# A change to a kernel

A Trainium2 kernel in Tile for eight cores. Each change is traced through the code before it is run; then its result is given, and at the end why.

## The inputs

From the reference program:

~~~python
kernel_name = 'mk_adaln_d1_jaxref_r8_7fcaa9'
~~~

The reference program's inputs, by name, type and shape, before any split over the cores:

~~~text
L0_attn_x: bfloat16 [8, 256, 256]
L0_attn_W_qkv: bfloat16 [8192, 256]
L0_attn_W_z: bfloat16 [4096, 256]
L0_attn_W_b: bfloat16 [32, 256]
L0_attn_W_a: bfloat16 [32, 256]
L0_attn_conv_w: bfloat16 [8192, 4]
L0_attn_dt_bias: bfloat16 [32]
L0_attn_A_log: bfloat16 [32]
L0_attn_norm_w: bfloat16 [128]
L0_attn_W_out: bfloat16 [256, 4096]
L0_ffn_w_gate: bfloat16 [256, 1024]
L0_ffn_w_up: bfloat16 [256, 1024]
L0_ffn_w_down: bfloat16 [1024, 256]
L0_c: bfloat16 [8, 256]
L0_wmod: bfloat16 [256, 1536]
~~~

## The kernel

This version passes the check below.

~~~python
import math
import concourse.bass as bass
from concourse import mybir
BF = mybir.dt.bfloat16
F32 = mybir.dt.float32
OP = mybir.AluOpType
AF = mybir.ActivationFunctionType
AX = mybir.AxisListType
GROUPS = [list(range(8))]
MESH = ("core_a", "core_b", "hbm")
B, T, C = 8, 256, 256
LN_SHIFT = 40.0
def input_shard_spec():
    return {
        "L0_attn_W_z": (MESH, None),
        "L0_attn_W_b": (MESH, None),
        "L0_attn_W_a": (MESH, None),
        "L0_attn_dt_bias": (MESH,),
        "L0_attn_A_log": (MESH,),
        "L0_attn_W_out": (None, MESH),
    }
def kernel(tc, ins, outs):
    nc = tc.nc
    out = outs[0]
    V, S, G, PE, SP = nc.vector, nc.scalar, nc.gpsimd, nc.tensor, nc.sync
    pid = nc.sync.partition_id()
    x_in = ins["L0_attn_x"]
    wqkv_in = ins["L0_attn_W_qkv"]
    conv_in = ins["L0_attn_conv_w"]
    with (
        tc.tile_pool(name="const", bufs=1) as cp,
        tc.tile_pool(name="work", bufs=2) as wk,
        tc.tile_pool(name="inv", bufs=2) as w1,
        tc.tile_pool(name="keep", bufs=8) as kp,
        tc.tile_pool(name="psa", bufs=2, space=bass.MemoryType.PSUM) as ppa,
        tc.tile_pool(name="psb", bufs=2, space=bass.MemoryType.PSUM) as ppb,
        tc.tile_pool(name="psc", bufs=2, space=bass.MemoryType.PSUM) as ppc,
        tc.tile_pool(name="psd", bufs=2, space=bass.MemoryType.PSUM) as ppd,
        tc.tile_pool(name="dram", bufs=1, space=bass.MemoryType.DRAM) as dp,
    ):
        raw_cm = tc.tile_pool(name="raw", bufs=1)
        rw = raw_cm.__enter__()
        pools = {"a": ppa, "b": ppb, "c": ppc, "d": ppd}
        turn = {}
        def bank(q):
            turn[q] = turn.get(q, -1) + 1
            return q[turn[q] % len(q)]
        def ps(name, q="abcd"):
            q = bank(q)
            return pools[q].tile([128, 512], F32, name=name, tag="ps" + q)
        def order(later, earlier):
            tc.add_manual_dep(later.ins, earlier.ins.name,
                              mybir.DependencyInfo(mybir.DependencyClass.NoSync, mybir.DependencyReason.DATA),
                              reason="table order")
        def psb(name, q="abcd"):
            q = bank(q)
            return pools[q].tile([128, 1024], BF, name=name, tag="ps" + q)
        x_sb = rw.tile([128, 16, C], BF, name="x_sb")
        c8 = rw.tile([8, C], BF, name="c8")
        SP.dma_start(out=c8[:], in_=ins["L0_c"][:])
        for b in range(0, B, 2):
            SP.dma_start(out=x_sb[:, 2 * b:2 * b + 4, :], in_=x_in[b:b + 2].rearrange("b (n p) c -> p (b n) c", p=128))
        wmod = rw.tile([128, 2, 1536], BF, name="wmod")
        wmod_v = ins["L0_wmod"].rearrange("(k p) f -> p k f", p=128)
        S.dma_start(out=wmod[:, :, 0:512], in_=wmod_v[:, :, 0:512])
        wba8 = rw.tile([8, C], BF, name="wba8")
        S.dma_start(out=wba8[0:4], in_=ins["L0_attn_W_b"][:])
        S.dma_start(out=wba8[4:8], in_=ins["L0_attn_W_a"][:])
        S.dma_start(out=wmod[:, :, 512:1536], in_=wmod_v[:, :, 512:1536])
        wraw = rw.tile([128, 8, C], BF, name="wraw")
        convw = rw.tile([128, 8, 4], BF, name="convw")
        for base, n, t0 in ((0, 256, 0), (2048, 256, 2), (4096, 512, 4)):
            SP.dma_start(out=wraw[:, t0:t0 + n // 128, :],
                         in_=wqkv_in[bass.ds(pid * n + base, n), :].rearrange("(n p) c -> p n c", p=128))
            SP.dma_start(out=convw[:, t0:t0 + n // 128, :],
                         in_=conv_in[bass.ds(pid * n + base, n), :].rearrange("(n p) c -> p n c", p=128))
        dtb = cp.tile([128, 4], BF, name="dtb")
        alog = cp.tile([128, 4], BF, name="alog")
        SP.dma_start(out=dtb[:], in_=ins["L0_attn_dt_bias"][:].partition_broadcast(128))
        SP.dma_start(out=alog[:], in_=ins["L0_attn_A_log"][:].partition_broadcast(128))
        wzraw = rw.tile([128, 4, C], BF, name="wzraw")
        SP.dma_start(out=wzraw[:], in_=ins["L0_attn_W_z"].rearrange("(n p) c -> p n c", p=128))
        woraw = rw.tile([128, 2, 512], BF, name="woraw")
        SP.dma_start(out=woraw[:], in_=ins["L0_attn_W_out"].rearrange("(n p) d -> p n d", p=128))
        normw = rw.tile([128, 1], BF, name="normw")
        SP.dma_start(out=normw[:], in_=ins["L0_attn_norm_w"][:].rearrange("(p o) -> p o", o=1))
        x_own = cp.tile([128, 2, C], BF, name="x_own")
        for b in range(B):
            SP.dma_start(out=x_own[(b % 4) * 32:(b % 4) * 32 + 32, b // 4, :], in_=x_in[b, bass.ds(pid * 32, 32), :])
        ident = cp.tile([128, 128], BF, name="ident")
        G.memset(ident[:], 0.0)
        G.affine_select(out=ident[:], in_=ident[:], pattern=[[-1, 128]], compare_op=OP.not_equal, fill=1.0,
                        base=0, channel_multiplier=1)
        half_shift = cp.tile([128, 2], F32, name="half_shift")
        G.memset(half_shift[:, 0:1], -0.5 * LN_SHIFT * math.log(2.0))
        G.memset(half_shift[:, 1:2], 0.5 * LN_SHIFT * math.log(2.0))
        ones_bf = cp.tile([128, 1], BF, name="ones_bf")
        G.memset(ones_bf[:], 1.0)
        ones_f = cp.tile([128, 128], F32, name="ones_f")
        G.memset(ones_f[:], 1.0)
        utri = cp.tile([128, 128], F32, name="utri")
        G.affine_select(out=utri[:], in_=ones_f[:], pattern=[[1, 128]], compare_op=OP.is_ge, fill=0.0,
                        base=0, channel_multiplier=-1)
        onehot = rw.tile([8, 2, 128], F32, name="onehot")
        G.memset(onehot[:], 1.0)
        for p in range(2):
            G.affine_select(out=onehot[:, p, :], in_=onehot[:, p, :], pattern=[[1, 128]], compare_op=OP.is_ge,
                            fill=0.0, base=128 * p, channel_multiplier=-32)
            G.affine_select(out=onehot[:, p, :], in_=onehot[:, p, :], pattern=[[-1, 128]], compare_op=OP.is_ge,
                            fill=0.0, base=31 - 128 * p, channel_multiplier=32)
        two_i = cp.tile([128, 128], BF, name="two_i")
        G.memset(two_i[:], 0.0)
        G.affine_select(out=two_i[:], in_=two_i[:], pattern=[[-1, 128]], compare_op=OP.not_equal, fill=2.0,
                        base=0, channel_multiplier=1)
        two_ib = two_i[:].rearrange("p (o t) -> p o t", o=1).to_broadcast([128, 4, 128])
        neg = rw.tile([32, 386], F32, name="neg")
        G.memset(neg[:], -1e30)
        zero = cp.tile([128, 258], BF, name="zero")
        G.memset(zero[:], 0.0)
        NSYS, N, PITCH, MAT = 128, 16, 2064, 16512
        grow_d = dp.tile([32, 386], F32, name="grow_d")
        SP.dma_start(out=grow_d[:], in_=neg[:])
        sysm = [dp.tile([NSYS * PITCH], BF, name=f"sysm{i}") for i in range(4)]
        sysv = [dp.tile([NSYS * PITCH], BF, name=f"sysv{i}") for i in range(8)]
        def zero_fill(g):
            for t in sysv[2 * g:2 * g + 2]:
                SP.dma_start(out=t[:].rearrange("(p g f) -> p g f", p=128, f=258),
                             in_=zero[:].rearrange("p (o f) -> p o f", o=1).to_broadcast([128, 8, 258]))
        def blocks(t):
            return t[:].rearrange("(s x) -> s x", x=PITCH)[:, 0:N * 128].rearrange("s (a w) -> s a w", w=128)[:, :, 0:N]
        def mats(t, b):
            return t[:].rearrange("(m y) -> m y", y=MAT)[(b % 2) * 8:(b % 2) * 8 + 8, 0:16384].rearrange("m (r w) -> r m w", w=128)
        ptc = psb("ptc")
        for k in range(2):
            PE.transpose(ptc[:, k * 8:k * 8 + 8], c8[:, k * 128:(k + 1) * 128], ident[0:8, 0:8])
        wbaT = cp.tile([128, 2, 8], BF, name="wbaT")
        sc = rw.tile([128, 2, 8], F32, name="sc")
        c_f = rw.tile([128, 2, 8], F32, name="c_f")
        c_e = rw.tile([128, 2, 8], F32, name="c_e")
        V.tensor_copy(c_f[:].rearrange("p k b -> p (k b)"), ptc[:, 0:16])
        S.preload_act_table_set("natural_log_exp_and_others")
        S.activation(c_e[:], c_f[:], AF.Abs)
        S.activation(c_e[:], c_e[:], AF.Exp, scale=-1.0)
        V.scalar_tensor_tensor(sc[:], c_f[:], 0.0, c_e[:], OP.is_ge, OP.max)
        V.tensor_scalar(c_e[:], c_e[:], 1.0, None, OP.add)
        V.reciprocal(c_e[:], c_e[:])
        V.tensor_tensor(sc[:], sc[:], c_e[:], OP.mult)
        V.tensor_tensor(sc[:], sc[:], c_f[:], OP.mult)
        sc3 = rw.tile([128, 2, 8, 3], BF, name="sc3")
        res = rw.tile([128, 2, 8], F32, name="res")
        V.tensor_copy(sc3[:, :, :, 0], sc[:])
        V.tensor_tensor(res[:], sc[:], sc3[:, :, :, 0], OP.subtract)
        V.tensor_copy(sc3[:, :, :, 1], res[:])
        V.tensor_tensor(res[:], res[:], sc3[:, :, :, 1], OP.subtract)
        V.tensor_copy(sc3[:, :, :, 2], res[:])
        pm = ps("pm")
        for blk in range(12):
            for k in range(2):
                PE.matmul(pm[:, blk * 24:blk * 24 + 24], wmod[:, k, blk * 128:(blk + 1) * 128],
                          sc3[:, k, :, :].rearrange("p b j -> p (b j)"), start=(k == 0), stop=(k == 1))
        modT = cp.tile([128, 12, 8], F32, name="modT")
        for a0, a1 in ((0, 4), (4, 12)):
            V.tensor_reduce(modT[:, a0:a1].rearrange("p a b -> p (a b)"),
                            pm[:, a0 * 24:a1 * 24].rearrange("p (a j) -> p a j", j=3), axis=AX.X, op=OP.add)
            m0 = 2 if a0 == 0 else 8
            V.tensor_scalar(modT[:, m0:m0 + 2, :], modT[:, m0:m0 + 2, :], 1.0, None, OP.add)
        def clamp_gate(ap, shape):
            sg = rw.tile(shape, F32, name=f"sg{shape[0]}")
            V.tensor_scalar(sg[:], ap, 0.0, 2.0, OP.is_ge, OP.mult)
            V.scalar_tensor_tensor(ap, ap, -1.0, ap, OP.mult, OP.max)
            V.tensor_scalar(ap, ap, 0.25, None, OP.max)
            V.scalar_tensor_tensor(ap, sg[:], -1.0, ap, OP.add, OP.mult)
        hT = cp.tile([128, 2, B * T], BF, name="hT")
        mv = rw.tile([128, 16, 2], F32, name="mv")
        rstd = rw.tile([128, 16], F32, name="rstd")
        lnexp = []
        for b in range(B):
            for i in (2 * b, 2 * b + 1):
                st = rw.tile([128, 6], F32, name="st", bufs=8)
                V.bn_stats(st[:], x_sb[:, i, :])
                V.bn_aggr(mv[:, i, :], st[:])
            V.tensor_scalar(rstd[:, 2 * b:2 * b + 2], mv[:, 2 * b:2 * b + 2, 1], 1e-5, None, OP.add)
            S.activation(rstd[:, 2 * b:2 * b + 2], rstd[:, 2 * b:2 * b + 2], AF.Ln)
            lnexp.append(S.activation(rstd[:, 2 * b:2 * b + 2], rstd[:, 2 * b:2 * b + 2], AF.Exp, scale=-0.5))
            xn = rw.tile([128, 2, C], BF, name="xn", bufs=8)
            pt = psb("pth")
            for i in range(2):
                V.tensor_scalar(xn[:, i, :], x_sb[:, 2 * b + i, :], mv[:, 2 * b + i, 0:1], rstd[:, 2 * b + i:2 * b + i + 1],
                                OP.subtract, OP.mult)
                for k in range(2):
                    PE.transpose(pt[:, k * 256 + i * 128:k * 256 + (i + 1) * 128], xn[:, i, k * 128:(k + 1) * 128], ident[:])
            S.activation(hT[:, 0, b * T:(b + 1) * T], pt[:, 0:256], AF.Identity,
                         scale=modT[:, 2, b:b + 1], bias=modT[:, 0, b:b + 1])
            S.activation(hT[:, 1, b * T:(b + 1) * T], pt[:, 256:512], AF.Identity,
                         scale=modT[:, 3, b:b + 1], bias=modT[:, 1, b:b + 1])
        wT = cp.tile([128, 2, 1024], BF, name="wT")
        wzT = cp.tile([128, 2, 512], BF, name="wzT")
        for k in range(2):
            pt = psb("ptw")
            for n in range(8):
                PE.transpose(pt[:, n * 128:(n + 1) * 128], wraw[:, n, k * 128:(k + 1) * 128], ident[:])
            (V.tensor_copy if k == 0 else S.copy)(wT[:, k, :], pt[:])
        pt = psb("ptz")
        for k in range(2):
            for n in range(4):
                PE.transpose(pt[:, k * 512 + n * 128:k * 512 + (n + 1) * 128], wzraw[:, n, k * 128:(k + 1) * 128], ident[:])
        S.copy(wzT[:].rearrange("p k f -> p (k f)"), pt[:])
        wo = cp.tile([128, 4, C], BF, name="wo")
        pt = psb("pto")
        for h in range(4):
            for n in range(2):
                PE.transpose(pt[:, h * 256 + n * 128:h * 256 + (n + 1) * 128], woraw[:, n, h * 128:(h + 1) * 128], ident[:])
        nwf = cp.tile([128, 1], F32, name="nwf")
        V.tensor_copy(nwf[:], normw[:])
        V.tensor_scalar(wo[:].rearrange("p h c -> p (h c)"), pt[:], nwf[:], None, OP.mult)
        diag = cp.tile([128, 8, 4, 128], BF, name="diag")
        for n in range(8):
            G.affine_select(out=diag[:, n], in_=convw[:, n, :].rearrange("p (j o) -> p j o", o=1).to_broadcast([128, 4, 128]),
                            pattern=[[0, 4], [-1, 128]], compare_op=OP.is_equal, fill=0.0, base=0, channel_multiplier=1)
        ptb = psb("ptb")
        for k in range(2):
            PE.transpose(ptb[:, k * 8:k * 8 + 8], wba8[:, k * 128:(k + 1) * 128], ident[0:8, 0:8])
        V.tensor_copy(wbaT[:].rearrange("p k b -> p (k b)"), ptb[:, 0:16])
        clamp_gate(modT[:, 4:6, :], [128, 2, 8])
        pg = ps("pg")
        n = 0
        for j in range(3):
            for k in range(2):
                PE.matmul(pg[0:8, 0:256], sc3[:, k, :, j], wmod[:, k, 1280:1536], start=(n == 0), stop=(n == 5))
                n += 1
        gbrow = rw.tile([8, 256], F32, name="gbrow")
        V.tensor_copy(gbrow[:], pg[0:8, 0:256])
        clamp_gate(gbrow[:], [8, 256])
        gbt = cp.tile([128, 2, 256], F32, name="gbt")
        for p in range(2):
            pgb = ps("pgb")
            PE.matmul(pgb[:, 0:256], onehot[:, p, :], gbrow[:], start=True, stop=True)
            V.tensor_copy(gbt[:, p, :], pgb[:, 0:256])
        raw_cm.__exit__(None, None, None)
        p1_cm = tc.tile_pool(name="p1", bufs=2, reuse_waits="tile")
        p1 = p1_cm.__enter__()
        bias8 = cp.tile([128, 8], F32, name="bias8")
        G.memset(bias8[:], 0.0)
        V.tensor_copy(bias8[:, 4:8], dtb[:])
        colt = cp.tile([128, 16, 4], F32, name="colt")
        pba = ps("pba")
        for i in range(16):
            for k in range(2):
                PE.matmul(pba[:, i * 8:(i + 1) * 8], hT[:, k, i * 128:(i + 1) * 128], wbaT[:, k, :], start=(k == 0), stop=(k == 1))
        ba = cp.tile([128, 16, 8], F32, name="ba")
        V.tensor_tensor(ba[:], pba[:, 0:128].rearrange("p (i h) -> p i h", h=8),
                        bias8[:].rearrange("p (o h) -> p o h", o=1).to_broadcast([128, 16, 8]), OP.add)
        ab = cp.tile([128, 16, 8], F32, name="ab")
        S.activation(ab[:], ba[:], AF.Abs)
        S.activation(ab[:], ab[:], AF.Exp, scale=-1.0)
        S.activation(ab[:], ab[:], AF.Ln, bias=1.0)
        ea = cp.tile([128, 4], F32, name="ea")
        S.activation(ea[:], alog[:], AF.Exp)
        lnb = cp.tile([128, 16, 4], F32, name="lnb")
        V.scalar_tensor_tensor(lnb[:], ba[:, :, 0:4], 0.0, ab[:, :, 0:4], OP.min, OP.subtract)
        spl = cp.tile([128, 16, 4], F32, name="spl")
        V.scalar_tensor_tensor(spl[:], ba[:, :, 4:8], 0.0, ab[:, :, 4:8], OP.max, OP.add)
        ld = cp.tile([128, 16, 4], F32, name="ld")
        V.scalar_tensor_tensor(ld[:], spl[:], -1.0, ea[:].rearrange("p (o h) -> p o h", o=1).to_broadcast([128, 16, 4]),
                               OP.mult, OP.mult)
        ldp = cp.tile([128, 8, 2, 4], F32, name="ldp")
        G.memset(ldp[:], 0.0)
        ldv = ld[:].rearrange("p (b i) h -> p b i h", i=2)
        V.tensor_copy(ldp[:, :, 1, :], ldv[:, :, 0, :])
        ld2 = ld[:].rearrange("p i h -> p (i h)")
        ldp2 = ldp[:].rearrange("p b i h -> p (b i h)")
        pgc = ps("pgc")
        PE.matmul(pgc[:, 0:64], utri[:], ld2, start=True, stop=False)
        PE.matmul(pgc[:, 0:64], ones_f[:], ldp2, start=False, stop=True)
        V.tensor_tensor(colt[:], lnb[:], pgc[:, 0:64].rearrange("p (i h) -> p i h", h=4), OP.subtract)
        V.tensor_scalar(colt[:], colt[:], LN_SHIFT * math.log(2.0), None, OP.add)
        pgr = ps("pgr")
        ldr = cp.tile([128, 2, 2, 8, 4], F32, name="ldr")
        G.memset(ldr[:, 1, 0], 0.0)
        G.tensor_copy(ldr[:, 0], ld[:].rearrange("p (b i) h -> p i b h", i=2))
        G.tensor_copy(ldr[:, 1, 1], ldv[:, :, 0, :])
        PE.matmul(pgr[0:64, 0:128], ldr[:, 0].rearrange("p i b h -> p (i b h)"), utri[:], start=True, stop=False)
        PE.matmul(pgr[0:64, 0:128], ldr[:, 1].rearrange("p i b h -> p (i b h)"), ones_f[:], start=False, stop=True)
        grow = cp.tile([64, 128], F32, name="grow")
        V.tensor_copy(grow[:], pgr[0:64, 0:128])
        SP.dma_start(out=grow_d[:, 1:129], in_=grow[0:32])
        SP.dma_start(out=grow_d[:, 129:257], in_=grow[32:64])
        SP.dma_start(out=grow_d[:, 258:386], in_=grow[32:64])
        zs = cp.tile([128, 16, 512], BF, name="zs")
        def zgate(before):
            last = None
            for i in range(16):
                pz = ps("pz", "cd")
                for k in range(2):
                    PE.matmul(pz[:], hT[:, k, i * 128:(i + 1) * 128], wzT[:, k, :], start=(k == 0), stop=(k == 1))
                sl = S.activation(zs[:, i, :], pz[:], AF.Silu)
                for s_ in before:
                    order(sl, s_)
                silus.append(sl)
        silus = []
        tabled = []
        state = {}
        def phase1(b):
            q1 = "cd" if b < 4 and b % 2 else "ab"
            e = p1.tile([128, 4, 386], F32, name="e", bufs=3)
            SP.dma_start(out=e[:].rearrange("p h t -> p (h t)"),
                         in_=grow_d[b * 4:b * 4 + 4, :].rearrange("h t -> (h t)").partition_broadcast(128))
            qp = p1.tile([128, 8, 260], BF, name="qp")
            G.memset(qp[:, :, 0:4], 0.0)
            for n2 in range(4):
                pq = ps("pq", q1)
                for n in range(2):
                    for k in range(2):
                        ct = 2 * n2 + n
                        PE.matmul(pq[:, n * 256:(n + 1) * 256], wT[:, k, ct * 128:(ct + 1) * 128],
                                  hT[:, k, b * T:(b + 1) * T], start=(k == 0), stop=(k == 1))
                S.copy(qp[:, 2 * n2:2 * n2 + 2, 4:260], pq[:].rearrange("p (n t) -> p n t", n=2))
            qk = p1.tile([128, 4, 256], BF, name="qk")
            sq = p1.tile([128, 4, 256], BF, name="sq", bufs=1)
            for n2 in range(2):
                pc = ps("pc", q1)
                for n in range(2):
                    ct = 2 * n2 + n
                    for j in range(4):
                        PE.matmul(pc[:, n * 256:(n + 1) * 256], diag[:, ct, j, :], qp[:, ct, 1 + j:257 + j],
                                  start=(j == 0), stop=(j == 3))
                V.tensor_copy(qk[:, 2 * n2:2 * n2 + 2, :], pc[:].rearrange("p (n t) -> p n t", n=2))
                S.activation(sq[:, 2 * n2:2 * n2 + 2, :], pc[:].rearrange("p (n t) -> p n t", n=2), AF.Square)
            pn = ps("pn", q1)
            for i in range(2):
                for ct in range(4):
                    PE.matmul(pn[:, i * 4 + ct:i * 4 + ct + 1], sq[:, ct, i * 128:(i + 1) * 128], ones_bf[:],
                              start=True, stop=True)
            nrm = p1.tile([128, 2, 4], F32, name="nrm")
            V.tensor_scalar(nrm[:], pn[:, 0:8].rearrange("p (i n) -> p i n", n=4), 1e-24, None, OP.max)
            epsq = kp.tile([128, 2, 2], F32, name="epsq")
            V.tensor_scalar(epsq[:], nrm[:, :, 0:2], 1e-6, None, OP.mult)
            nk = p1.tile([128, 2, 2], F32, name="nk")
            lnn = p1.tile([128, 2, 2], F32, name="lnn")
            act_lnn = S.activation(lnn[:], nrm[:, :, 2:4], AF.Ln, scale=2.0 ** LN_SHIFT)
            act_nk = S.activation(nk[:], lnn[:], AF.Exp, scale=0.5, bias=half_shift[:, 0:1])
            col = p1.tile([128, 2, 2, 2], F32, name="col")
            for i in range(2):
                V.tensor_tensor(col[:, i], colt[:, 2 * b + i, :].rearrange("p (a c) -> p a c", c=2),
                                lnn[:, i, :].rearrange("p (a o) -> p a o", o=1).to_broadcast([128, 2, 2]), OP.subtract)
            r = kp.tile([128, 2, 512], BF, name="r")
            for i in range(2):
                pv = ps("pv", q1)
                for h in range(4):
                    for j in range(4):
                        PE.matmul(pv[:, h * 128:(h + 1) * 128], qp[:, 4 + h, 1 + j + i * 128:129 + j + i * 128],
                                  diag[:, 4 + h, j, :], start=(j == 0), stop=(j == 3))
                V.tensor_tensor(r[:, i, :].rearrange("p (a f) -> p a f", a=2), pv[:].rearrange("p (a f) -> p a f", a=2),
                                nk[:, i, :].rearrange("p (a o) -> p a o", o=1).to_broadcast([128, 2, 256]), OP.mult)
            kk0 = p1.tile([128, 2, 256], BF, name="kk0")
            qk0 = p1.tile([128, 2, 256], BF, name="qk0")
            kq1 = p1.tile([128, 2, 2, 128], BF, name="kq1")
            pk0, pq0, pk1 = ps("pk0", q1), ps("pq0", q1), ps("pk1", q1)
            for a in range(2):
                PE.matmul(pk0[:, a * 256:(a + 1) * 256], qk[:, 2 + a, 0:128], qk[:, 2 + a, :], start=True, stop=True)
                PE.matmul(pq0[:, a * 256:(a + 1) * 256], qk[:, 2 + a, 0:128], qk[:, a, :], start=True, stop=True)
                PE.matmul(pk1[:, a * 128:(a + 1) * 128], qk[:, 2 + a, 128:256], qk[:, 2 + a, 128:256], start=True, stop=True)
                PE.matmul(pk1[:, 256 + a * 128:256 + (a + 1) * 128], qk[:, 2 + a, 128:256], qk[:, a, 128:256], start=True, stop=True)
            S.copy(kk0[:].rearrange("p a t -> p (a t)"), pk0[:])
            S.copy(qk0[:].rearrange("p a t -> p (a t)"), pq0[:])
            S.copy(kq1[:].rearrange("p w a t -> p (w a t)"), pk1[:])
            def colb(i):
                return col[:, i].rearrange("p a c -> p (a c)").rearrange("p (h o) -> p h o", o=1).to_broadcast([128, 4, 128])
            G.tensor_tensor(e[:, :, 1:129], e[:, :, 1:129], colb(0), OP.add)
            G.tensor_tensor(e[:, :, 129:257], e[:, :, 129:257], colb(0), OP.add)
            G.tensor_tensor(e[:, :, 258:386], e[:, :, 258:386], colb(1), OP.add)
            for o in (1, 258):
                G.affine_select(out=e[:, :, o:o + 128], in_=e[:, :, o:o + 128], pattern=[[0, 4], [1, 128]],
                                compare_op=OP.is_ge, fill=-1e30, base=0, channel_multiplier=-1)
            d = p1.tile([128, 4, 386], BF, name="d")
            act_d = S.activation(d[:].rearrange("p h t -> p (h t)"), e[:].rearrange("p h t -> p (h t)"), AF.Exp)
            if silus:
                for a_ in (act_lnn, act_nk, act_d):
                    order(a_, back)
            else:
                tabled.extend((act_lnn, act_nk, act_d))
            at = kp.tile([128, 4, 384], BF, name="at")
            ptile = kp.tile([128, 4, 384], BF, name="ptile")
            for dst, src0, w, off in ((at, kk0, 0, 0), (ptile, qk0, 1, 1)):
                V.tensor_tensor(dst[:, :, 0:256].rearrange("p (a c) t -> p a c t", c=2),
                                src0[:].rearrange("p a (o t) -> p a o t", o=1).to_broadcast([128, 2, 2, 256]),
                                d[:, :, off:off + 256].rearrange("p (a c) t -> p a c t", c=2), OP.mult)
                V.tensor_tensor(dst[:, :, 256:384].rearrange("p (a c) t -> p a c t", c=2),
                                kq1[:, w].rearrange("p a (o t) -> p a o t", o=1).to_broadcast([128, 2, 2, 128]),
                                d[:, :, 257 + off:385 + off].rearrange("p (a c) t -> p a c t", c=2), OP.mult)
            sm = mats(sysm[b // 2], b)
            for i in range(2):
                o = i * 256
                SP.dma_start(out=sm[:, i * 4:(i + 1) * 4, :], in_=at[:, :, o:o + 128])
                G.affine_select(out=at[:, :, o:o + 128].rearrange("p h (q c) -> p h q c", c=N),
                                in_=at[:, :, o:o + 128].rearrange("p h (q c) -> p h q c", c=N),
                                pattern=[[0, 4], [N, 8], [0, N]], compare_op=OP.is_gt, fill=0.0, base=0, channel_multiplier=-1)
            state[b] = (at, ptile, r, epsq)
        def invert(g, E):
            m = w1.tile([128, N, N], BF, name="m")
            SP.dma_start(out=m[:], in_=blocks(sysm[g]))
            v = w1.tile([128, N, N], F32, name="v")
            G.memset(v[:], 0.0)
            G.affine_select(out=v[:], in_=v[:], pattern=[[1, N], [-1, N]], compare_op=OP.not_equal, fill=1.0,
                            base=0, channel_multiplier=0)
            for j in range(N - 1, 0, -1):
                tmp = w1.tile([128, N * N // 4], F32, name="tmp")
                tv = tmp[:, 0:j * (N - j)].rearrange("p (a c) -> p a c", c=N - j)
                E.tensor_tensor(tv, m[:, 0:j, j:j + 1].to_broadcast([128, j, N - j]),
                                v[:, j:j + 1, j:N].to_broadcast([128, j, N - j]), OP.mult)
                E.tensor_tensor(v[:, 0:j, j:N], v[:, 0:j, j:N], tv, OP.subtract)
            vb = w1.tile([128, 2, N, N], BF, name="vb")
            E.tensor_copy(vb[:, 0], v[:])
            E.tensor_copy(vb[:, 1], v[:].rearrange("p a c -> p c a"))
            for w in range(2):
                SP.dma_start(out=blocks(sysv[2 * g + w]), in_=vb[:, w])
        send = [kp.tile([128, 8, 2, 4, 32], BF, name="send", bufs=1), None]
        def phase2(b):
            at, ptile, r, epsq = state.pop(b)
            bt = wk.tile([128, 8, 128], BF, name="bt")
            bm = wk.tile([128, 8, 128], BF, name="bm")
            SP.dma_start(out=bt[:], in_=mats(sysv[b // 2 * 2], b))
            SP.dma_start(out=bm[:], in_=mats(sysv[b // 2 * 2 + 1], b))
            nq, sq_ = ("a", "b") if b % 2 else ("c", "d")
            def four(q, lhs, rhs):
                p = ps("p4", q)
                for h in range(4):
                    PE.matmul(p[:, h * 128:(h + 1) * 128], lhs(h), rhs(h), start=True, stop=True)
                return p
            def hcol(t, h):
                return t[:, h * 128:(h + 1) * 128]
            xts = []
            for i in range(2):
                def ad(h, i=i):
                    return at[:, h, i * 256:i * 256 + 128]
                def bmi(h, i=i):
                    return bm[:, i * 4 + h, :]
                def bti(h, i=i):
                    return bt[:, i * 4 + h, :]
                def evac(p, nm):
                    t = wk.tile([128, 512], BF, name=nm)
                    S.copy(t[:], p[:])
                    return t
                def plus(x, p, op, nm):
                    t = wk.tile([128, 512], BF, name=nm)
                    V.tensor_tensor(t[:], x, p[:], op)
                    return t
                def hc(t):
                    return lambda h: hcol(t, h)
                er = evac(four(nq, ad, bmi), "er")
                et = evac(four(nq, bmi, ad), "et")
                t1 = plus(bt[:, i * 4:(i + 1) * 4, :].rearrange("p h t -> p (h t)"), four(nq, hc(er), bti), OP.subtract, "t1")
                e2 = evac(four(nq, hc(et), hc(er)), "e2")
                e2t = evac(four(nq, hc(er), hc(et)), "e2t")
                t2 = plus(t1[:], four(nq, hc(e2), hc(t1)), OP.add, "t2")
                e4 = evac(four(nq, hc(e2t), hc(e2)), "e4")
                xt = plus(t2[:], four(nq, hc(e4), hc(t2)), OP.add, f"xt{i}")
                xts.append(xt)
            w = wk.tile([128, 2, 512], BF, name="w")
            pw = four(sq_, lambda h: hcol(xts[0], h), lambda h: hcol(r[:, 0], h))
            S.copy(w[:, 0, :], pw[:])
            px = four(sq_, lambda h: at[:, h, 128:256], lambda h: hcol(w[:, 0], h))
            r1 = wk.tile([128, 512], BF, name="r1")
            V.tensor_tensor(r1[:], r[:, 1, :], px[:], OP.subtract)
            pw = four(sq_, lambda h: hcol(xts[1], h), lambda h: hcol(r1, h))
            S.copy(w[:, 1, :], pw[:])
            og = wk.tile([128, 2, 512], BF, name="og")
            pT = psb("pT", sq_)
            for i in range(2):
                po = ps("pO", sq_)
                for h in range(4):
                    hs = slice(h * 128, (h + 1) * 128)
                    if i == 0:
                        PE.matmul(po[:, hs], ptile[:, h, 0:128], w[:, 0, hs], start=True, stop=True)
                    else:
                        PE.matmul(po[:, hs], ptile[:, h, 128:256], w[:, 0, hs], start=True, stop=False)
                        PE.matmul(po[:, hs], ptile[:, h, 256:384], w[:, 1, hs], start=False, stop=True)
                ms = wk.tile([128, 2, 2], F32, name="ms")
                junk = wk.tile([128, 128], BF, name="junk", bufs=1)
                for h in range(4):
                    S.activation(junk[:], po[:, h * 128:(h + 1) * 128], AF.Square,
                                 accum_out=ms[:].rearrange("p a c -> p (a c)")[:, h:h + 1])
                V.scalar_tensor_tensor(ms[:], ms[:], 1.0 / 128, epsq[:, i, :].rearrange("p (a o) -> p a o", o=1).to_broadcast([128, 2, 2]),
                                       OP.mult, OP.add)
                S.activation(ms[:], ms[:], AF.Ln, scale=2.0 ** LN_SHIFT)
                S.activation(ms[:], ms[:], AF.Exp, scale=-0.5, bias=half_shift[:, 1:2])
                for h in range(4):
                    hs = slice(h * 128, (h + 1) * 128)
                    V.scalar_tensor_tensor(og[:, i, hs], po[:, hs], ms[:].rearrange("p a c -> p (a c)")[:, h:h + 1],
                                           zs[:, 2 * b + i, hs], OP.mult, OP.mult)
                for h in range(4):
                    PE.transpose(pT[:, h * 256 + i * 128:h * 256 + (i + 1) * 128], og[:, i, h * 128:(h + 1) * 128], ident[:])
            ogT = wk.tile([128, 4, 256], BF, name="ogT")
            V.tensor_copy(ogT[:].rearrange("p h t -> p (h t)"), pT[:])
            pu = ps("pu", sq_)
            for cb in range(2):
                for h in range(4):
                    PE.matmul(pu[:, cb * 256:(cb + 1) * 256], wo[:, h, cb * 128:(cb + 1) * 128], ogT[:, h, :],
                              start=(h == 0), stop=(h == 3))
            for cb in range(2):
                S.mul(send[b // 4][:, :, cb, b % 4, :], pu[:, cb * 256:(cb + 1) * 256].rearrange("p (r t) -> p r t", r=8),
                      modT[:, 4 + cb, b:b + 1])
        recv = [None, None]
        def exchange(p):
            recv[p] = fp.tile([128, 8, 2, 4, 32], BF, name="recv", bufs=1)
            with tc.collective(replica_groups=GROUPS, shared_outs=[recv[p][:]], sems=1) as cc:
                (sem,) = cc.sems
                inc = cc.remote_dma_broadcast_einops(
                    recv[p][:].rearrange("p r a b t -> p r (a b t)"), send[p][:].rearrange("p r a b t -> p r (a b t)"),
                    remote_sem=sem, rearrange="R p S f -> S p R f")
                cc.wait_inc(sem, inc, acquire=[recv[p][:]])
        mine = [None, None]
        every = [None, None]
        def ffn(p):
            fq = "ac" if p == 0 else "abcd"
            mine[p] = fp.tile([128, C], BF, name="mine")
            every[p] = fp.tile([128, 8, C], BF, name="every")
            pa = ps("pxa", fq)
            for cb in range(2):
                for r_ in range(8):
                    PE.matmul(pa[:, cb * 128:(cb + 1) * 128], recv[p][:, r_, cb].rearrange("p b t -> p (b t)"), ident[:],
                              start=(r_ == 0), stop=(r_ == 7))
            x2 = fp.tile([128, C], F32, name="x2")
            V.tensor_tensor(x2[:], x_own[:, p, :], pa[:, 0:256], OP.add)
            st = fp.tile([128, 6], F32, name="st")
            mv2 = fp.tile([128, 2], F32, name="mv2")
            rs2 = fp.tile([128, 1], F32, name="rs2")
            V.bn_stats(st[:], x2[:])
            V.bn_aggr(mv2[:], st[:])
            V.tensor_scalar(rs2[:], mv2[:, 1:2], 1e-5, None, OP.add)
            S.activation(rs2[:], rs2[:], AF.Ln)
            S.activation(rs2[:], rs2[:], AF.Exp, scale=-0.5)
            xn2 = fp.tile([128, C], BF, name="xn2")
            V.tensor_scalar(xn2[:], x2[:], mv2[:, 0:1], rs2[:], OP.subtract, OP.mult)
            pt = psb("pt2", fq)
            for k in range(2):
                PE.transpose(pt[:, k * 128:(k + 1) * 128], xn2[:, k * 128:(k + 1) * 128], ident[:])
            h2f = fp.tile([128, 2, 4, 32], F32, name="h2f")
            h2 = fp.tile([128, 2, 4, 32], BF, name="h2")
            def mb(base):
                return modT[:, base:base + 2, 4 * p:4 * p + 4].rearrange("p k (b o) -> p k b o", o=1).to_broadcast([128, 2, 4, 32])
            V.tensor_tensor(h2f[:], pt[:, 0:256].rearrange("p (k b t) -> p k b t", k=2, b=4), mb(8), OP.mult)
            V.tensor_tensor(h2[:], h2f[:], mb(6), OP.add)
            h2v = h2[:].rearrange("p k b t -> p k (b t)")
            ha = fp.tile([128, 2, 4, 128], F32, name="ha")
            gs = fp.tile([128, 2, 512], F32, name="gs")
            hh = gs[:].rearrange("p k (r t) -> p k r t", r=4)
            for blk in range(2):
                pgt, pup = ps("pgt", fq), ps("pup", fq)
                for q in range(4):
                    for dst, wsrc in ((pgt, wg), (pup, wu)):
                        for k in range(2):
                            PE.matmul(dst[:, q * 128:(q + 1) * 128],
                                      wsrc[:, k, blk * 512:(blk + 1) * 512].rearrange("p (i r) -> p r i", r=4)[:, q, :],
                                      h2v[:, k, :], start=(k == 0), stop=(k == 1))
                if p == 1:
                    S.activation(gs[:, blk, :], pgt[:], AF.Silu)
                else:
                    g_ = gs[:, blk, :]
                    S.activation(g_, pgt[:], AF.Abs)
                    S.activation(g_, g_, AF.Exp, scale=-1.0)
                    S.activation(g_, g_, AF.Ln, bias=1.0)
                    V.scalar_tensor_tensor(g_, pgt[:], 0.0, g_, OP.min, OP.subtract)
                    S.activation(g_, g_, AF.Exp)
                    V.tensor_tensor(g_, g_, pgt[:], OP.mult)
                V.tensor_tensor(hh[:, blk].rearrange("p r t -> p (r t)"), gs[:, blk, :], pup[:], OP.mult)
                S.activation(ha[:, blk], hh[:, blk], AF.Abs)
            mx = fp.tile([128, 2, 2, 128], F32, name="mx")
            mn = fp.tile([128, 2, 2, 128], F32, name="mn")
            hp = ha[:].rearrange("p k (a c) t -> p k a c t", c=2)
            for blk in range(2):
                V.tensor_tensor(mx[:, blk], hp[:, blk, :, 0, :], hp[:, blk, :, 1, :], OP.max)
                V.tensor_tensor(mn[:, blk], hp[:, blk, :, 0, :], hp[:, blk, :, 1, :], OP.min)
            th = fp.tile([128, 2, 128], F32, name="th")
            t2 = fp.tile([128, 2, 128], F32, name="t2")
            V.tensor_tensor(th[:], mx[:, :, 0, :], mx[:, :, 1, :], OP.min)
            V.tensor_tensor(t2[:], mn[:, :, 0, :], mn[:, :, 1, :], OP.max)
            V.tensor_tensor(th[:], th[:], t2[:], OP.max)
            hs = fp.tile([128, 2, 4, 128], BF, name="hs")
            V.tensor_tensor(ha[:], ha[:], th[:].rearrange("p k (o t) -> p k o t", o=1).to_broadcast([128, 2, 4, 128]), OP.is_ge)
            V.tensor_tensor(hs[:], ha[:], hh, OP.mult)
            pd = ps("pd", fq)
            n_ = 0
            for blk in range(2):
                for q in range(4):
                    PE.matmul(pd[:, 0:256], hs[:, blk, q, :], wd[:, blk, q, :], start=(n_ == 0), stop=(n_ == 7))
                    n_ += 1
            yo = fp.tile([128, C], F32, name="yo")
            V.tensor_tensor(yo[:], gbt[:, p, :], pd[:, 0:256], OP.mult)
            V.tensor_tensor(mine[p][:], yo[:], x2[:], OP.add)
            with tc.collective(replica_groups=GROUPS, shared_outs=[every[p][:]], sems=1) as cc:
                (sem,) = cc.sems
                inc = cc.remote_dma_broadcast_einops(every[p][:], mine[p][:], remote_sem=sem, repeat="R p f -> S p R f")
                cc.wait_inc(sem, inc, acquire=[every[p][:]])
            for bl in range(4):
                SP.dma_start(out=out[4 * p + bl].rearrange("(r i) c -> i r c", r=8), in_=every[p][bl * 32:(bl + 1) * 32])
        zero_fill(0)
        zero_fill(1)
        for b in range(4):
            phase1(b)
            if b % 2:
                invert(b // 2, V)
        zgate(tabled)
        back = S.preload_act_table_set("natural_log_exp_and_others")
        for s_ in silus:
            order(back, s_)
        zero_fill(2)
        zero_fill(3)
        for b in range(4, 8):
            phase1(b)
            if b % 2:
                invert(b // 2, V)
        for b in range(4):
            phase2(b)
        p1_cm.__exit__(None, None, None)
        fp_cm = tc.tile_pool(name="ffn", bufs=1, reuse_waits="tile")
        fp = fp_cm.__enter__()
        wg = fp.tile([128, 2, 1024], BF, name="wg")
        SP.dma_start(out=wg[:], in_=ins["L0_ffn_w_gate"].rearrange("(k p) f -> p k f", p=128))
        wu = fp.tile([128, 2, 1024], BF, name="wu")
        SP.dma_start(out=wu[:], in_=ins["L0_ffn_w_up"].rearrange("(k p) f -> p k f", p=128))
        wd = fp.tile([128, 2, 4, C], BF, name="wd")
        SP.dma_start(out=wd[:], in_=ins["L0_ffn_w_down"].rearrange("(k p r) c -> p k r c", p=128, r=4))
        exchange(0)
        send[1] = kp.tile([128, 8, 2, 4, 32], BF, name="send", bufs=1)
        for b in range(4, 8):
            phase2(b)
        ffn(0)
        exchange(1)
        ffn(1)
        fp_cm.__exit__(None, None, None)
~~~

## The check

Each version is built for the chip and then run in the instruction-level simulator with its race detector on. The run must end, and the outputs must be finite and agree with the reference within bounds. A version can fail by a data race, a semaphore race, a deadlock, NaN or inf, wrong values, a read of memory that it has not written, or a refusal by the build. The simulator fills memory that was never written with NaN and refuses most reads of bytes that still belong to an earlier tile. Tile gives a tile its slot at its first write; tiles of one tag take their slots in the order in which the code first writes them, while other ready work may be reordered; a deadlock over slots is found when the kernel is built.

## Change 1, to the kernel above

~~~diff
--- before.py
+++ after.py
@@ -57,16 +57,15 @@
             return pools[q].tile([128, 1024], BF, name=name, tag="ps" + q)
         x_sb = rw.tile([128, 16, C], BF, name="x_sb")
         c8 = rw.tile([8, C], BF, name="c8")
+        S.preload_act_table_set("natural_log_exp_and_others")
         SP.dma_start(out=c8[:], in_=ins["L0_c"][:])
-        for b in range(0, B, 2):
-            SP.dma_start(out=x_sb[:, 2 * b:2 * b + 4, :], in_=x_in[b:b + 2].rearrange("b (n p) c -> p (b n) c", p=128))
+        for b0, b1 in ((0, 1), (1, 3), (3, 5), (5, 8)):
+            SP.dma_start(out=x_sb[:, 2 * b0:2 * b1, :], in_=x_in[b0:b1].rearrange("b (n p) c -> p (b n) c", p=128))
         wmod = rw.tile([128, 2, 1536], BF, name="wmod")
         wmod_v = ins["L0_wmod"].rearrange("(k p) f -> p k f", p=128)
         S.dma_start(out=wmod[:, :, 0:512], in_=wmod_v[:, :, 0:512])
+        S.dma_start(out=wmod[:, :, 512:1536], in_=wmod_v[:, :, 512:1536])
         wba8 = rw.tile([8, C], BF, name="wba8")
-        S.dma_start(out=wba8[0:4], in_=ins["L0_attn_W_b"][:])
-        S.dma_start(out=wba8[4:8], in_=ins["L0_attn_W_a"][:])
-        S.dma_start(out=wmod[:, :, 512:1536], in_=wmod_v[:, :, 512:1536])
         wraw = rw.tile([128, 8, C], BF, name="wraw")
         convw = rw.tile([128, 8, 4], BF, name="convw")
         for base, n, t0 in ((0, 256, 0), (2048, 256, 2), (4096, 512, 4)):
@@ -74,6 +73,8 @@
                          in_=wqkv_in[bass.ds(pid * n + base, n), :].rearrange("(n p) c -> p n c", p=128))
             SP.dma_start(out=convw[:, t0:t0 + n // 128, :],
                          in_=conv_in[bass.ds(pid * n + base, n), :].rearrange("(n p) c -> p n c", p=128))
+        SP.dma_start(out=wba8[0:4], in_=ins["L0_attn_W_b"][:])
+        SP.dma_start(out=wba8[4:8], in_=ins["L0_attn_W_a"][:])
         dtb = cp.tile([128, 4], BF, name="dtb")
         alog = cp.tile([128, 4], BF, name="alog")
         SP.dma_start(out=dtb[:], in_=ins["L0_attn_dt_bias"][:].partition_broadcast(128))
@@ -87,34 +88,12 @@
         x_own = cp.tile([128, 2, C], BF, name="x_own")
         for b in range(B):
             SP.dma_start(out=x_own[(b % 4) * 32:(b % 4) * 32 + 32, b // 4, :], in_=x_in[b, bass.ds(pid * 32, 32), :])
+        neg = rw.tile([32, 386], F32, name="neg")
+        G.memset(neg[:], -1e30)
         ident = cp.tile([128, 128], BF, name="ident")
         G.memset(ident[:], 0.0)
         G.affine_select(out=ident[:], in_=ident[:], pattern=[[-1, 128]], compare_op=OP.not_equal, fill=1.0,
                         base=0, channel_multiplier=1)
-        half_shift = cp.tile([128, 2], F32, name="half_shift")
-        G.memset(half_shift[:, 0:1], -0.5 * LN_SHIFT * math.log(2.0))
-        G.memset(half_shift[:, 1:2], 0.5 * LN_SHIFT * math.log(2.0))
-        ones_bf = cp.tile([128, 1], BF, name="ones_bf")
-        G.memset(ones_bf[:], 1.0)
-        ones_f = cp.tile([128, 128], F32, name="ones_f")
-        G.memset(ones_f[:], 1.0)
-        utri = cp.tile([128, 128], F32, name="utri")
-        G.affine_select(out=utri[:], in_=ones_f[:], pattern=[[1, 128]], compare_op=OP.is_ge, fill=0.0,
-                        base=0, channel_multiplier=-1)
-        onehot = rw.tile([8, 2, 128], F32, name="onehot")
-        G.memset(onehot[:], 1.0)
-        for p in range(2):
-            G.affine_select(out=onehot[:, p, :], in_=onehot[:, p, :], pattern=[[1, 128]], compare_op=OP.is_ge,
-                            fill=0.0, base=128 * p, channel_multiplier=-32)
-            G.affine_select(out=onehot[:, p, :], in_=onehot[:, p, :], pattern=[[-1, 128]], compare_op=OP.is_ge,
-                            fill=0.0, base=31 - 128 * p, channel_multiplier=32)
-        two_i = cp.tile([128, 128], BF, name="two_i")
-        G.memset(two_i[:], 0.0)
-        G.affine_select(out=two_i[:], in_=two_i[:], pattern=[[-1, 128]], compare_op=OP.not_equal, fill=2.0,
-                        base=0, channel_multiplier=1)
-        two_ib = two_i[:].rearrange("p (o t) -> p o t", o=1).to_broadcast([128, 4, 128])
-        neg = rw.tile([32, 386], F32, name="neg")
-        G.memset(neg[:], -1e30)
         zero = cp.tile([128, 258], BF, name="zero")
         G.memset(zero[:], 0.0)
         NSYS, N, PITCH, MAT = 128, 16, 2064, 16512
@@ -137,22 +116,38 @@
         sc = rw.tile([128, 2, 8], F32, name="sc")
         c_f = rw.tile([128, 2, 8], F32, name="c_f")
         c_e = rw.tile([128, 2, 8], F32, name="c_e")
-        V.tensor_copy(c_f[:].rearrange("p k b -> p (k b)"), ptc[:, 0:16])
-        S.preload_act_table_set("natural_log_exp_and_others")
+        sc3 = rw.tile([128, 2, 8, 3], BF, name="sc3")
+        res = rw.tile([128, 2, 8], F32, name="res")
+        S.copy(c_f[:].rearrange("p k b -> p (k b)"), ptc[:, 0:16])
         S.activation(c_e[:], c_f[:], AF.Abs)
         S.activation(c_e[:], c_e[:], AF.Exp, scale=-1.0)
-        V.scalar_tensor_tensor(sc[:], c_f[:], 0.0, c_e[:], OP.is_ge, OP.max)
-        V.tensor_scalar(c_e[:], c_e[:], 1.0, None, OP.add)
-        V.reciprocal(c_e[:], c_e[:])
-        V.tensor_tensor(sc[:], sc[:], c_e[:], OP.mult)
-        V.tensor_tensor(sc[:], sc[:], c_f[:], OP.mult)
-        sc3 = rw.tile([128, 2, 8, 3], BF, name="sc3")
-        res = rw.tile([128, 2, 8], F32, name="res")
-        V.tensor_copy(sc3[:, :, :, 0], sc[:])
-        V.tensor_tensor(res[:], sc[:], sc3[:, :, :, 0], OP.subtract)
-        V.tensor_copy(sc3[:, :, :, 1], res[:])
-        V.tensor_tensor(res[:], res[:], sc3[:, :, :, 1], OP.subtract)
-        V.tensor_copy(sc3[:, :, :, 2], res[:])
+        S.activation(c_e[:], c_e[:], AF.Ln, bias=1.0)
+        G.tensor_scalar(sc[:], c_f[:], 0.0, None, OP.min)
+        G.tensor_tensor(sc[:], sc[:], c_e[:], OP.subtract)
+        S.activation(sc[:], sc[:], AF.Exp)
+        G.tensor_tensor(sc[:], sc[:], c_f[:], OP.mult)
+        G.tensor_copy(sc3[:, :, :, 0], sc[:])
+        G.tensor_tensor(res[:], sc[:], sc3[:, :, :, 0], OP.subtract)
+        G.tensor_copy(sc3[:, :, :, 1], res[:])
+        G.tensor_tensor(res[:], res[:], sc3[:, :, :, 1], OP.subtract)
+        G.tensor_copy(sc3[:, :, :, 2], res[:])
+        half_shift = cp.tile([128, 2], F32, name="half_shift")
+        G.memset(half_shift[:, 0:1], -0.5 * LN_SHIFT * math.log(2.0))
+        G.memset(half_shift[:, 1:2], 0.5 * LN_SHIFT * math.log(2.0))
+        ones_bf = cp.tile([128, 1], BF, name="ones_bf")
+        G.memset(ones_bf[:], 1.0)
+        ones_f = cp.tile([128, 128], F32, name="ones_f")
+        G.memset(ones_f[:], 1.0)
+        utri = cp.tile([128, 128], F32, name="utri")
+        G.affine_select(out=utri[:], in_=ones_f[:], pattern=[[1, 128]], compare_op=OP.is_ge, fill=0.0,
+                        base=0, channel_multiplier=-1)
+        onehot = rw.tile([8, 2, 128], F32, name="onehot")
+        G.memset(onehot[:], 1.0)
+        for p in range(2):
+            G.affine_select(out=onehot[:, p, :], in_=onehot[:, p, :], pattern=[[1, 128]], compare_op=OP.is_ge,
+                            fill=0.0, base=128 * p, channel_multiplier=-32)
+            G.affine_select(out=onehot[:, p, :], in_=onehot[:, p, :], pattern=[[-1, 128]], compare_op=OP.is_ge,
+                            fill=0.0, base=31 - 128 * p, channel_multiplier=32)
         pm = ps("pm")
         for blk in range(12):
             for k in range(2):
@@ -185,7 +180,7 @@
             xn = rw.tile([128, 2, C], BF, name="xn", bufs=8)
             pt = psb("pth")
             for i in range(2):
-                V.tensor_scalar(xn[:, i, :], x_sb[:, 2 * b + i, :], mv[:, 2 * b + i, 0:1], rstd[:, 2 * b + i:2 * b + i + 1],
+                (G if b >= 5 else V).tensor_scalar(xn[:, i, :], x_sb[:, 2 * b + i, :], mv[:, 2 * b + i, 0:1], rstd[:, 2 * b + i:2 * b + i + 1],
                                 OP.subtract, OP.mult)
                 for k in range(2):
                     PE.transpose(pt[:, k * 256 + i * 128:k * 256 + (i + 1) * 128], xn[:, i, k * 128:(k + 1) * 128], ident[:])
@@ -421,7 +416,7 @@
             bm = wk.tile([128, 8, 128], BF, name="bm")
             SP.dma_start(out=bt[:], in_=mats(sysv[b // 2 * 2], b))
             SP.dma_start(out=bm[:], in_=mats(sysv[b // 2 * 2 + 1], b))
-            nq, sq_ = ("a", "b") if b % 2 else ("c", "d")
+            nq, sq_ = ("a", "b") if b % 2 and b > 3 else ("c", "d")
             def four(q, lhs, rhs):
                 p = ps("p4", q)
                 for h in range(4):
@@ -476,18 +471,32 @@
                         PE.matmul(po[:, hs], ptile[:, h, 128:256], w[:, 0, hs], start=True, stop=False)
                         PE.matmul(po[:, hs], ptile[:, h, 256:384], w[:, 1, hs], start=False, stop=True)
                 ms = wk.tile([128, 2, 2], F32, name="ms")
-                junk = wk.tile([128, 128], BF, name="junk", bufs=1)
-                for h in range(4):
-                    S.activation(junk[:], po[:, h * 128:(h + 1) * 128], AF.Square,
-                                 accum_out=ms[:].rearrange("p a c -> p (a c)")[:, h:h + 1])
+                ms4 = ms[:].rearrange("p a c -> p (a c)")
+                if b < 7:
+                    o2 = wk.tile([128, 512], BF, name="o2")
+                    S.activation(o2[:], po[:], AF.Square)
+                    o2v = o2[:].rearrange("p (h d) -> p h d", h=4)
+                    oa = wk.tile([128, 4, 64], BF, name="oa")
+                    ob = wk.tile([128, 4, 32], F32, name="ob")
+                    G.tensor_tensor(oa[:], o2v[:, :, 0:64], o2v[:, :, 64:128], OP.add)
+                    G.tensor_tensor(ob[:], oa[:, :, 0:32], oa[:, :, 32:64], OP.add)
+                    V.tensor_reduce(ms4, ob[:], axis=AX.X, op=OP.add)
+                else:
+                    junk = wk.tile([128, 128], BF, name="junk", bufs=1)
+                    for h in range(4):
+                        S.activation(junk[:], po[:, h * 128:(h + 1) * 128], AF.Square, accum_out=ms4[:, h:h + 1])
                 V.scalar_tensor_tensor(ms[:], ms[:], 1.0 / 128, epsq[:, i, :].rearrange("p (a o) -> p a o", o=1).to_broadcast([128, 2, 2]),
                                        OP.mult, OP.add)
                 S.activation(ms[:], ms[:], AF.Ln, scale=2.0 ** LN_SHIFT)
                 S.activation(ms[:], ms[:], AF.Exp, scale=-0.5, bias=half_shift[:, 1:2])
-                for h in range(4):
-                    hs = slice(h * 128, (h + 1) * 128)
-                    V.scalar_tensor_tensor(og[:, i, hs], po[:, hs], ms[:].rearrange("p a c -> p (a c)")[:, h:h + 1],
-                                           zs[:, 2 * b + i, hs], OP.mult, OP.mult)
+                if b < 7:
+                    zg = zs[:, 2 * b + i, :].rearrange("p (h d) -> p h d", h=4)
+                    G.tensor_tensor(zg, zg, ms4.rearrange("p (h o) -> p h o", o=1).to_broadcast([128, 4, 128]), OP.mult)
+                    V.tensor_tensor(og[:, i, :], po[:], zs[:, 2 * b + i, :], OP.mult)
+                else:
+                    for h in range(4):
+                        hs = slice(h * 128, (h + 1) * 128)
+                        V.scalar_tensor_tensor(og[:, i, hs], po[:, hs], ms4[:, h:h + 1], zs[:, 2 * b + i, hs], OP.mult, OP.mult)
                 for h in range(4):
                     PE.transpose(pT[:, h * 256 + i * 128:h * 256 + (i + 1) * 128], og[:, i, h * 128:(h + 1) * 128], ident[:])
             ogT = wk.tile([128, 4, 256], BF, name="ogT")
@@ -588,6 +597,7 @@
             yo = fp.tile([128, C], F32, name="yo")
             V.tensor_tensor(yo[:], gbt[:, p, :], pd[:, 0:256], OP.mult)
             V.tensor_tensor(mine[p][:], yo[:], x2[:], OP.add)
+        def gather(p):
             with tc.collective(replica_groups=GROUPS, shared_outs=[every[p][:]], sems=1) as cc:
                 (sem,) = cc.sems
                 inc = cc.remote_dma_broadcast_einops(every[p][:], mine[p][:], remote_sem=sem, repeat="R p f -> S p R f")
@@ -599,7 +609,7 @@
         for b in range(4):
             phase1(b)
             if b % 2:
-                invert(b // 2, V)
+                invert(b // 2, G)
         zgate(tabled)
         back = S.preload_act_table_set("natural_log_exp_and_others")
         for s_ in silus:
@@ -609,9 +619,8 @@
         for b in range(4, 8):
             phase1(b)
             if b % 2:
-                invert(b // 2, V)
-        for b in range(4):
-            phase2(b)
+                invert(b // 2, G)
+            phase2(b - 4)
         p1_cm.__exit__(None, None, None)
         fp_cm = tc.tile_pool(name="ffn", bufs=1, reuse_waits="tile")
         fp = fp_cm.__enter__()
@@ -625,7 +634,9 @@
         send[1] = kp.tile([128, 8, 2, 4, 32], BF, name="send", bufs=1)
         for b in range(4, 8):
             phase2(b)
+        exchange(1)
         ffn(0)
-        exchange(1)
+        gather(0)
         ffn(1)
+        gather(1)
         fp_cm.__exit__(None, None, None)
~~~

### Trace

1. The diff, hunk by hunk.
 - The table preload moves to the top of the ACT queue. The `x_sb` loads split as batches 0, 1-2, 3-4, 5-7. The `wba8` loads move to SP.
 - `neg` moves up. `half_shift`, `ones_bf`, `ones_f`, `utri`, `onehot` move below `sc3`. `two_i`/`two_ib` disappear.
 - The SiLU of `c` is rebuilt from Abs, Exp, Ln, Exp on ACT, with Pool arithmetic.
 - `xn` for b >= 5 goes to Pool.
 - `phase2` uses banks c/d for every b < 4. It gains `o2`, `oa`, `ob` in `wk`, and Pool scales `zs` in place.
 - `gather(p)` is split out of `ffn`. `invert` runs on Pool. `phase2(b - 4)` is interleaved with `phase1(b)`. `exchange(1)` precedes `ffn(0)`.

2. Loads. The slices `2 * b0:2 * b1` are 0:2, 2:6, 6:10, 10:16, which cover all 16 rows. `wba8[0:4]` and `[4:8]` are still written before `ptb` reads them. Moved constants: `half_shift` is first read in `phase1`, `utri` and `ones_f` at `pgc`, and `onehot` at `pgb`, all later. `neg` is filled before `grow_d` is stored. No remaining line names `two_i` or `two_ib`.

3. SiLU. The new value is c * exp(min(c,0) - ln(1+exp(-|c|))), which equals c * sigmoid(c). For c = -20 the exponent is about -20, finite. `ptc` is in PSUM and is read by `S.copy`, a legal reader. Every Pool operand (`sc`, `c_f`, `c_e`, `res`, `sc3`) is in SBUF. Pool on `xn` reads `x_sb`, `mv`, `rstd`, also SBUF. Closed.

4. `phase2` arithmetic. `o2` [128,512] is written by ACT from `po`. `oa` sums halves 0:64 and 64:128, `ob` sums 0:32 and 32:64, and `tensor_reduce` takes [128,4,32] to `ms4` [128,4] in fp32. All 128 squares per head are counted once. Extra bf16 rounding enters in `o2`, `oa` and `zs`, about 0.4% per element at most and largely averaged in the sum. Does the in-place `zg` spoil a later read? Row `2 * b + i` is used by one trip only, and `og` reads it after the scaling. Pool never touches `po`. The last batch, b = 7, keeps the old path.

5. PSUM in the interleaving. With b < 4, `nq` is c and `sq_` is d. In pool d the first writes run: pw, px, pw, po(0), pT, po(1), pu. With two slots, pT holds one while po(1) takes the slot of po(0) after `og` row 0, and pu takes that of po(1). No cycle appears. `phase1(4..7)` uses a and b, so the two do not meet.

6. `exchange(1)` before `ffn(0)`. `recv` has `bufs=1`, so `recv[1]` needs `recv[0]` released, and `recv[0]` is read by the `pa` matmuls of `ffn(0)`, later in code. Is there a cycle? Those matmuls need only `exchange(0)` and the PSUM slots of a/c, neither of which depends on `recv[1]`. Other ready work may be reordered ahead of the blocked first write, so the slot can come free. `mine`, `every` and `x2` of p = 1 are first written in `ffn(1)`, after `gather(0)`. The dataflow is acyclic, though a leaning on reordering remains.

7. Pool `invert`. It reads and writes `m`, `v`, `tmp`, `vb`, all SBUF, with the same shapes. `sysv[0..3]` are written by inverts 0 and 1 before `phase2(0..3)` loads them.

8. Space. `wk` has `bufs=2`; `o2` is 1024 B, `oa` 4*64*2 = 512, `ob` 4*32*4 = 512, so growth is 4096 B. `junk` stays for b = 7. Is there room while `p1` is open? Bytes per partition, padded to 32:
 - `cp`: hT 8192, wT 4096, wzT 2048, wo 2048, diag 8192, gbt 2048, zs 16384 make 43008. x_own 1024, ident 256, ones_f 512, utri 512, zero 544, modT 384 make 3232. colt 256, ba 512, ab 512, lnb, spl, ld, ldp 256 each, ldr 512, grow 512 make 3328. Eight small tiles (dtb, alog, half_shift, ones_bf, wbaT, nwf, bias8, ea) make 256. Sum 49824.
 - `wk`: bt, bm, w, og, ogT at 2048 make 10240; er, et, t1, e2, e2t, t2, e4, xt0, xt1, r1 at 1024 make 10240; ms 32. That is 20512 x 2 = 41024, plus junk 256, plus the new 4096. Sum 45376.
 - `w1`: (512 + 1024 + 256 + 1024) x 2 = 5632.
 - `kp`: (3072 + 3072 + 2048 + 32) x 8 = 65792, plus send 4096. Sum 69888.
 - `p1`: e 6176 x 3 = 18528; sq 2048; (qp 4160, qk 2048, kk0, qk0, kq1 3072, d 3104, four small 128) = 12512 x 2 = 25024. Sum 45600.
 - Total 49824 + 45376 + 5632 + 69888 + 45600 = 216320.

9. The limit. The Trainium skill's SBUF page gives 224 KiB active per partition on trn2, about 208 KiB usable once 16 KiB of DMA-descriptor scratch is taken. 208 KiB is 212992 B. The passing version totals 216320 - 4096 + 256 for `two_i` = 212480, which fits with 512 B over. The changed version is 3328 B beyond it. Could stacking save it? `raw` has exited before `p1` opens, which the sum already assumes; `cp`, `wk`, `w1` and `kp` stay open to the end. `fp` replaces `p1` only after `phase2(3)`, so it does not lower the peak. Nothing else shrinks.

10. Weighing. Arithmetic, producers, PSUM rotation and engine legality close. The `recv` slot depends on reordered work but shows no cycle. The byte total exceeds usable SBUF irrespective of schedule and would be met at the build, before anything runs. The reservation is that the usable figure is given as approximate. The forecast is a refusal for lack of space when `p1` is placed over the enlarged `wk`.

Verdict before the run: the build refuses it (chance of passing: 26 in 100).

### Result

The version was refused by the build.

~~~text
ValueError: Not enough space for pool "p1" with 44.53125 kb per partition, max_allocated=0 in MemoryType.SB. There was 41.125 kb per partition left
Pool allocated at kernel.py:265
~~~

## Trying a fix

Steps 8 and 9 found it. `p1` asks 44.53125 kb, 45600 B, as step 8 sums; 41.125 kb, 42112 B, is left. The gap is 3488 B, and doubled `o2`, `oa` and `ob` add 4096 B to `wk`. Slots of `r1`, already paid for and idle then, can hold all three.

~~~diff
--- before.py
+++ after.py
@@ -456,5 +456,5 @@
             S.copy(w[:, 0, :], pw[:])
             px = four(sq_, lambda h: at[:, h, 128:256], lambda h: hcol(w[:, 0], h))
-            r1 = wk.tile([128, 512], BF, name="r1")
+            r1 = wk.tile([128, 512], BF, name="r1", tag="r1")
             V.tensor_tensor(r1[:], r[:, 1, :], px[:], OP.subtract)
             pw = four(sq_, lambda h: hcol(xts[1], h), lambda h: hcol(r1, h))
@@ -474,9 +474,9 @@
                 ms4 = ms[:].rearrange("p a c -> p (a c)")
                 if b < 7:
-                    o2 = wk.tile([128, 512], BF, name="o2")
+                    o2 = wk.tile([128, 512], BF, name="o2", tag="r1")
                     S.activation(o2[:], po[:], AF.Square)
                     o2v = o2[:].rearrange("p (h d) -> p h d", h=4)
-                    oa = wk.tile([128, 4, 64], BF, name="oa")
-                    ob = wk.tile([128, 4, 32], F32, name="ob")
+                    oa = wk.tile([128, 4, 64], BF, name="oa", tag="r1")
+                    ob = wk.tile([128, 4, 32], F32, name="ob", tag="r1")
                     G.tensor_tensor(oa[:], o2v[:, :, 0:64], o2v[:, :, 64:128], OP.add)
                     G.tensor_tensor(ob[:], oa[:, :, 0:32], oa[:, :, 32:64], OP.add)
~~~

The four tiles share two 1024 B slots, so `wk` shrinks by 4096 B and `p1` fits with 608 B over. In code order at most two are live: `r1` is spent before `o2`, and `ob` needs the slot of `o2` only after `oa` is made, so no cycle arises. The remaining risk is what the space error hid, chiefly `recv[1]` waiting in `exchange(1)` for reads of `recv[0]` that `ffn(0)` makes later in the code. Chance of passing: 66 in 100.

The patched version passed the check.

The pass confirms that `p1` fits once `o2`, `oa` and `ob` live in the slots of `r1`; the patched version was not run on a chip. The patch cures the fault for the check. It gives up some overlap: the next `r1` may wait for the norm's scratch. Another place is `og[:, i, :]`, which could hold the squares, with `oa` made in place and `ob` on `bufs=1`: 3584 B saved; this was not run.

## Why change 1 failed

The rule comes from the code and the message: pools open together must fit in one SBUF partition, whatever the schedule. When `p1_cm.__enter__()` runs, `cp`, `wk`, `w1` and `kp` are open and `raw` is closed. What protected these lines before was a narrow margin, about 352 B if the budget was the same; no message prints that figure.

On a chip. The build refuses this version, so no program exists and nothing reaches a chip.

The trace in hindsight. The forecast was right, and steps 8 and 9 decided it.

Step 9 is false in "The changed version is 3328 B beyond it": the message gives a gap of 3488 B. With the other pools of step 8 at 170720 B, the builder's budget comes to 212832 B, 160 B under the assumed 212992. So "fits with 512 B over" becomes 352 B on the same budget. No printed line names those 160 B; the Trainium skill's SBUF page gives only about 208 KiB, and step 10 called it approximate.

The other sums of step 8 recount. Step 2 is false in placing the first read of `ones_f` at `pgc` and that of `onehot` at `pgb`: the `affine_select` that makes `utri` reads `ones_f` earlier, and the in-place `affine_select` calls read `onehot` earlier, though each still after its memset. Step 6 is false in saying that `every` of p = 1 is first written in `ffn(1)`: `ffn` only calls `tile()` for it, and the first write is in `gather(1)`, still after `gather(0)`. Neither slip bears on the verdict. Step 6's doubt over `recv` is settled for the check: the patched version keeps `exchange(1)` before `ffn(0)` with `bufs=1` on `recv`, and passes.

To carry over. When a change adds tiles to a pool that stays open while a large later pool opens, multiply the largest tile of each new tag by that tag's `bufs` (the pool's, unless the tile gives its own) and add up all open pools in bytes. Then look for slots already paid for whose tiles are spent when the new ones are written, and count how many are live at once before sharing them.
